# A change to a kernel

A Trainium2 kernel in raw Bass. Each change is traced through the code before it is run; then its result is given, and at the end why.

## The inputs

From the reference program:

~~~python
kernel_name = 'mk_recurrent_d1_jaxref_r4_ee35cf'
_drawn_inputs = setup_inputs
def setup_inputs(seed: int=0):
    np.random.seed(seed)
    _w = jnp.asarray
    def _L0_attn_setup():
        import jax, jax.numpy as jnp
        import numpy as np
        N_HEADS = 16
        ROPE_BASE = 10000.0
        def _rope(x):
            B, L, H, Dh = x.shape
            half = Dh // 2
            inv_freq = 1.0 / ROPE_BASE ** (jnp.arange(0, half, dtype=jnp.float32) / half)
            ang = jnp.arange(L, dtype=jnp.float32)[:, None] * inv_freq[None, :]
            cos = jnp.concatenate([jnp.cos(ang), jnp.cos(ang)], axis=-1).astype(x.dtype)
            sin = jnp.concatenate([jnp.sin(ang), jnp.sin(ang)], axis=-1).astype(x.dtype)
            cos = cos[None, :, None, :]
            sin = sin[None, :, None, :]
            x1, x2 = (x[..., :half], x[..., half:])
            rot = jnp.concatenate([-x2, x1], axis=-1)
            return x * cos + rot * sin
        key = jax.random.key(seed)
        k1, k2, k3 = jax.random.split(key, 3)
        B, L, D = (2, 512, 256)
        x = jax.random.normal(k1, (B, L, D), dtype=jnp.float32)
        w_qkv = jax.random.normal(k2, (3 * D, D), dtype=jnp.float32) * D ** (-0.5)
        w_out = jax.random.normal(k3, (D, D), dtype=jnp.float32) * D ** (-0.5)
        return {'x': x, 'w_qkv': w_qkv, 'w_out': w_out}
    _L0_attn_in = _L0_attn_setup()
    def _L0_ffn_setup():
        import jax, jax.numpy as jnp
        import numpy as np
        B, S, H, E, D = (4, 1024, 256, 8, 64)
        key = jax.random.key(seed)
        k0, k1, k2, k3, k4 = jax.random.split(key, 5)
        scale_h = 1.0 / np.sqrt(H)
        scale_d = 1.0 / np.sqrt(D)
        return {'x': jax.random.normal(k0, (B, S, H), dtype=jnp.float32), 'gate_w': jax.random.normal(k1, (E, H), dtype=jnp.float32) * scale_h, 'wg': jax.random.normal(k2, (E, H, D), dtype=jnp.float32) * scale_h, 'wu': jax.random.normal(k3, (E, H, D), dtype=jnp.float32) * scale_h, 'wd': jax.random.normal(k4, (E, D, H), dtype=jnp.float32) * scale_d}
    _L0_ffn_in = _L0_ffn_setup()
    _d = {'L0_attn_x': _L0_attn_in['x'], 'L0_attn_w_qkv': _L0_attn_in['w_qkv'], 'L0_attn_w_out': _L0_attn_in['w_out'], 'L0_ffn_gate_w': _L0_ffn_in['gate_w'], 'L0_ffn_wg': _L0_ffn_in['wg'], 'L0_ffn_wu': _L0_ffn_in['wu'], 'L0_ffn_wd': _L0_ffn_in['wd']}
    _x0 = _d['L0_attn_x']
    _d['L0_attn_x'] = jax.random.normal(jax.random.fold_in(jax.random.key(seed), 1), (2, 2048, 256), dtype=_x0.dtype)
    del _x0
    return _d
def setup_inputs(seed=0):
    import zlib
    import numpy as np
    out = dict(_drawn_inputs(seed))
    spreads = {}
    factors = {}
    for name, (base, spread) in spreads.items():
        noise = np.random.default_rng([zlib.crc32(name.encode()), seed]).standard_normal(out[name].shape)
        drawn = base * np.exp(spread * noise) if base else spread * noise
        out[name] = jnp.asarray(drawn.astype(out[name].dtype))
    for name, factor in factors.items():
        out[name] = (out[name] * factor).astype(out[name].dtype)
    return out
~~~

## The kernel

This version passes the check below. Parts that the changes do not touch are left out, as marked.

~~~python
import concourse.bass as bass
from concourse import mybir
from contextlib import ExitStack
def layer_kernel(nc, x_in, w_in, wout_in, wg_in, wu_in, wd_in, rope_in, ident_in, rank_in, out):
    F32, BF16 = mybir.dt.float32, mybir.dt.bfloat16
    ALU, ACT, AX = mybir.AluOpType, mybir.ActivationFunctionType, mybir.AxisListType
    B, L, D = 2, 2048, 256
    H, DH = 16, 16
    E, DE = 8, 64
    P = 128
    NT = B * L // P
    GT = 4
    NG = NT // GT
    W = GT * P
    KC = D // P
    NX = 4
    EC = E * DE // P
    QK = 2 * D
    VG = D + E
    NPART = 3
    QPARTS = (0, 0, 0, 1, 1, 1, 2)
    KPARTS = (0, 1, 2, 0, 1, 2, 0)
    KR = DH * len(QPARTS)
    KS = KR + NPART
    NM = NPART * 2 * KC
    HM = NM // 2
    NH = B * H
    KB = L // P
    QT = L // W
    SCALE = DH ** -0.5
    EPS = 1e-5
    STORES = QT + 1
    LOADS = 6
    AHEAD = KB + 3
    x_v = x_in.rearrange("b (t p) d -> p (b t) d", p=P)
    out_v = out.rearrange("b (t p) d -> p (b t) d", p=P)
    ctx = ExitStack()
    with ctx:
        def sb(name, shape, dt=F32):
            return ctx.enter_context(nc.sbuf_tensor(name, shape, dt))
        def sem(name):
            return ctx.enter_context(nc.semaphore(name))
        parts_d = nc.dram_tensor("parts_d", (NPART, 2, B * D, L), BF16, kind="Internal").ap()
        onum_d = nc.dram_tensor("onum_d", (B * D, L), F32, kind="Internal").ap()
        osum_d = nc.dram_tensor("osum_d", (NH, L), F32, kind="Internal").ap()
        orec_d = nc.dram_tensor("orec_d", (NH, L), F32, kind="Internal").ap()
        x_sb = sb("x_sb", [P, NT, D])
        v_sb = sb("v_sb", [P, NT, D])
        gate = sb("gate", [P, NT, D])
        w_sb = sb("w_sb", [P, KC, QK + VG])
        wg_sb = sb("wg_sb", [P, KC, E * DE])
        wu_sb = sb("wu_sb", [P, KC, E * DE])
        wd_sb = sb("wd_sb", [P, EC, D])
        wo_sb = sb("wo_sb", [P, KC, D])
        rope = sb("rope", [P, NT, 3 * DH // 2])
        ident = sb("ident", [P, P])
        ident_b = sb("ident_b", [P, P], BF16)
        rank = sb("rank", [P, E])
        stats = sb("stats", [P, NT, 6])
        mean = sb("mean", [P, NT])
        rstd = sb("rstd", [P, NT])
        tmp = sb("tmp", [P, 4, NT])
        ARENA = 21504
        arena = sb("arena", [P, ARENA])
        at = [0]
        def cut(shape, dt=F32):
            n = 1
            for s in shape:
                n *= s
            words = n * (2 if dt == BF16 else 4) // 4
            flat = arena[:, at[0]:at[0] + words]
            at[0] += words
            assert at[0] <= ARENA
            if dt == BF16:
                flat = flat.bitcast(BF16)
            if len(shape) == 1:
                return flat
            names = "abcd"[:len(shape)]
            return flat.rearrange(f"p ({' '.join(names)}) -> p {' '.join(names)}", **dict(zip(names, shape)))
        xn = [cut([GT, D]) for _ in range(2)]
        xnT = [cut([KC, W]) for _ in range(2)]
        qk_s = [cut([QK]) for _ in range(GT)]
        qk_q = [cut([QK], BF16) for _ in range(GT)]
        ra, rb, rq = cut([QK]), cut([QK]), cut([QK])
        parts = [cut([NPART, QK], BF16) for _ in range(2)]
        pst = cut([NM, W], BF16)
        hid = [cut([W]) for _ in range(2)]
        hid_m = [cut([W]) for _ in range(2)]
        hid_q = [cut([W]) for _ in range(2)]
        inter = cut([EC, W])
        choice = cut([GT, E, DE], BF16)
        logit = cut([GT, E])
# ... lines 93 to 96 left out
        at[0] = 0
# ... lines 98 to 100 left out
        kst = [cut([L], BF16) for _ in range(2)]
        prob = [cut([L]) for _ in range(2)]
        vst = [cut([KB, 32]) for _ in range(2)]
        osb = [cut([W]) for _ in range(2)]
        most = [cut([KB, 2]) for _ in range(2)]
        negm = cut([KB])
        mres = cut([KB])
        mpart = cut([P], BF16)
        mrow = cut([P], BF16)
        at[0] = 0
        sums = cut([NH * L // P])
        onum = cut([KC, L])
        orec = cut([KC, L])
        res = [cut([2, D]) for _ in range(2)]
        ps = ctx.enter_context(nc.psum_tensor("ps", [P, 8, 512], F32))
        def bank_b(i):
            return ps[:, i, :].bitcast(BF16)
        x_loaded = [sem(f"x_loaded{i}") for i in range(NX)]
        weights_loaded = sem("weights_loaded")
        stats_done = sem("stats_done")
        dve_step = sem("dve_step")
        var_ready = sem("var_ready")
# ... lines 123 to 130 left out
        pt_out = sem("pt_out")
# ... lines 132 to 135 left out
        mask_done = sem("mask_done")
# ... lines 137 to 141 left out
        wd_done = sem("wd_done")
# ... lines 143 to 146 left out
        a_reduced = [sem(f"a_reduced{i}") for i in range(2)]
        mpart_ready = sem("mpart_ready")
        mt_done = sem("mt_done")
        mrow_ready = sem("mrow_ready")
        shift_loaded = [sem(f"shift_loaded{i}") for i in range(2)]
        loaded = [sem(f"loaded{i}") for i in range(2)]
        scored = [sem(f"scored{i}") for i in range(2)]
        exp_done = [sem(f"exp_done{i}") for i in range(2)]
        pv_done = [sem(f"pv_done{i}") for i in range(2)]
        v_staged = [sem(f"v_staged{i}") for i in range(2)]
        o_out = [sem(f"o_out{i}") for i in range(2)]
        o_stored = [sem(f"o_stored{i}") for i in range(2)]
        sums_loaded = sem("sums_loaded")
        rec_ready = sem("rec_ready")
        rec_stored = sem("rec_stored")
        end_loaded = sem("end_loaded")
        normed = sem("normed")
        proj_done = sem("proj_done")
        res_ready = [sem(f"res_ready{i}") for i in range(2)]
        res_stored = [sem(f"res_stored{i}") for i in range(2)]
        PSTORES = 16 * NPART * 2
        NW = 8
        NP = NH // 2
        NB2 = KB // 2
        ENDT = KB // 2
        SETUP_STEPS = 8
        from_one = [rope_done, hit_ready, masked, parts_stored, squared, inter_ready, gate_ready, pt_done, qkv_out,
                    pt_out, wd_done, mask_done, *pv_done, *exp_done, *o_out, *o_stored, *a_reduced]
        counters_set = sem("counters_set")
        def past(n):
            return n + 1
        block = ctx.enter_context(nc.Block())
        def stack_loads(eng, head, qstack, kstack, done):
            rows = bass.ds(head * DH, DH)
            for qk, stack, order in ((0, qstack, QPARTS), (1, kstack, KPARTS)):
                for i in range(2):
                    if qk == 0:
                        src = parts_d[order[3 * i], qk, rows, :].unsqueeze(0).to_broadcast([3, DH, L])
                    else:
                        src = parts_d[:, qk, rows, :]
                    eng.dma_start(stack[3 * DH * i:3 * DH * (i + 1), :], src).then_inc(done, 16)
                eng.dma_start(stack[6 * DH:7 * DH, :], parts_d[order[6], qk, rows, :]).then_inc(done, 16)
        @block.sync
        def _(sp):
            n = NT // NX
            for i in range(NX):
                sp.dma_start(x_sb[:, i * n:(i + 1) * n, :], x_v[:, i * n:(i + 1) * n, :]).then_inc(x_loaded[i], 16)
            sp.wait_ge(counters_set, 1)
            for b in range(B):
                with sp.Fori(0, QT) as t:
                    sp.wait_ge(pt_out, past(t * (2 * GT) + (b * QT + 1) * 2 * GT))
                    for m in range(NPART * 2):
                        a, qk = divmod(m, 2)
                        sp.dma_start(parts_d[a, qk, b * D:(b + 1) * D, bass.ds(t * W, W)].rearrange(
                            "(c p) t -> p c t", p=P), pst[:, m * KC:(m + 1) * KC, :]).then_inc(parts_stored, 16)
            sp.wait_ge(parts_stored, past(PSTORES * NG))
            sp.wait_ge(gate_ready, past(2 * NG))
            sp.wait_ge(consts_ready, 2)
            def load_a(head, s):
                stack_loads(sp, head, qa[s], ka[s], a_loaded[s])
            def load(head, s):
                stack_loads(sp, head, qst[s], kst[s], loaded[s])
            def shift(head, s):
                sp.wait_ge(mrow_ready, head + 1)
                sp.dma_start(qst[s][KR:KS, :], mrow[0:NPART * KB, :]).then_inc(shift_loaded[s], 16)
            def store(head, s, pi):
                sp.wait_ge(o_out[s], past(pi + 1))
                for c in range(QT):
                    sp.dma_start(onum_d[bass.ds(head * DH, DH), c * W:(c + 1) * W],
                                 osb[s][32 * c + 1:32 * c + 1 + DH, :]).then_inc(o_stored[s], 16)
                sp.dma_start(osum_d[bass.ds(head, 1), :].rearrange("d (c t) -> (d c) t", c=QT),
                             osb[s][0:P:32, :]).then_inc(o_stored[s], 16)
            for s in range(2):
                load_a(s, s)
            for s in range(2):
                load(s, s)
            sp.wait_ge(a_scored[1], KB)
            load_a(2, 0)
            shift(0, 0)
            def pair(pi):
                for s in range(2):
                    n = pi * 2 + s
                    known = isinstance(n, int)
                    if not known or n + 3 < NH:
                        sp.wait_ge(a_scored[1], n * KB + 2 * KB)
                        load_a(n + 3, 1 - s)
                    if not known or n + 1 < NH:
                        shift(n + 1, 1 - s)
                    if not known or n + 2 < NH:
                        sp.wait_ge(scored[1], n * (2 * KB) + 2 * KB)
                        load(n + 2, s)
                    store(n, s, pi)
            with sp.Fori(0, NP - 2) as pi:
                pair(pi)
            pair(NP - 2)
            pair(NP - 1)
            for s in range(2):
                sp.wait_ge(o_stored[s], past(16 * STORES * NP))
            sp.dma_start(sums, osum_d.rearrange("h (c t) -> (h c) t", t=NH * L // P)).then_inc(sums_loaded, 16)
            sp.wait_ge(rec_ready, 1)
            sp.dma_start(orec_d.rearrange("h (c t) -> (h c) t", t=NH * L // P), sums).then_inc(rec_stored, 16)
            sp.wait_ge(rec_stored, 16)
            def end_load(b):
                for c in range(KC):
                    m = b * KC + c
                    sp.dma_start(onum[:, c, :], onum_d[m * P:(m + 1) * P, :]).then_inc(end_loaded, 16)
                    src = orec_d[m * P // DH:(m + 1) * P // DH, :].unsqueeze(1).to_broadcast([P // DH, DH, L])
                    sp.dma_start(orec[:, c, :], src).then_inc(end_loaded, 16)
            end_load(0)
            sp.wait_ge(proj_done, ENDT)
            end_load(1)
        @block.scalar
        def _(act):
            for dst, src in ((ident, ident_in), (w_sb, w_in), (wg_sb, wg_in), (wu_sb, wu_in), (rope, rope_in),
                             (rank, rank_in), (wd_sb, wd_in), (wo_sb, wout_in)):
                act.dma_start(dst[:], src).then_inc(weights_loaded, 16)
            act.wait_ge(counters_set, 1)
            act.wait_ge(var_ready, 1)
            nc.scalar.activation(tmp[:, 3, :], tmp[:, 2, :], ACT.Sqrt).then_inc(std_ready, 1)
            def xt_copy(n, s):
                for i in range(2):
                    act.wait_ge(xt_done, n * 2 + (i + 1))
                    nc.scalar.copy(xnT[s][:, :, i * 2 * P:(i + 1) * 2 * P],
                                   ps[:, 6 + i, :].rearrange("p (k t) -> p k t", k=KC)).then_inc(xt_out, 1)
            def group(n, s, has_next):
                if True:
                    act.wait_ge(rope_done, past(n * GT))
                    act.wait_ge(hit_ready, past(n))
                for j in range(GT):
                    o = 2 * (j % 2)
                    act.wait_ge(qkv_done, n * GT + (j + 1))
                    nc.scalar.copy(qk_s[j], ps[:, o, :])
                    nc.scalar.activation(qk_q[j], ps[:, o, :], ACT.Square)
                    nc.scalar.copy(v_sb[:, bass.ds(n * GT + j, 1), :], ps[:, o + 1, 0:D].unsqueeze(1))
                    nc.scalar.copy(logit[:, j, :], ps[:, o + 1, D:VG]).then_inc(qkv_out, 1)
                if has_next:
                    xt_copy(n + 1, 1 - s)
                for c in range(EC):
                    act.wait_ge(g_done, n * EC + (c + 1))
                    act.wait_ge(masked, past(n * EC + max(c - 1, 0)))
                    nc.scalar.activation(hid[c % 2], ps[:, 2 * (c % 2), :], ACT.Relu).then_inc(relu_done, 1)
                    for i in range(2):
                        if c == 0 and i == 0:
                            act.wait_ge(parts_stored, past(n * PSTORES))
                        act.wait_ge(pt_done, past((n * GT + c) * 2 + i + 1))
                        nc.scalar.copy(pst[:, i * HM:(i + 1) * HM, c * P:(c + 1) * P],
                                       bank_b(5)[:, 0:HM * P].rearrange("p (m t) -> p m t", m=HM)).then_inc(pt_out, 1)
                        if i == 0:
                            act.wait_ge(masked, past(n * EC + (c + 1)))
                            act.wait_ge(inter_ready, past(n * EC + max(c - 1, 0)))
                            nc.scalar.activation(hid_q[c % 2], hid_m[c % 2], ACT.Square).then_inc(squared, 1)
                for i in range(2):
                    act.wait_ge(wd_done, past(n * 2 + (i + 1)))
                    nc.scalar.activation(gate[:, bass.ds(n * GT + 2 * i, 2), :],
                                         ps[:, 6 + i, :].rearrange("p (t d) -> p t d", d=D),
# ... lines 302 to 308 left out
            with act.Fori(0, NP) as pi:
                for s in range(2):
                    for kb in range(KB):
                        act.wait_ge(pv_done[kb % 2], past(pi * KB + (s * NB2 + kb // 2)))
                        for c in range(QT):
                            act.wait_ge(scored[c % 2], pi * (4 * KB) + (s * 2 * KB + kb * 2 + c // 2 + 1))
                            nc.scalar.activation(prob[kb % 2][:, c * W:(c + 1) * W], ps[:, c % 2, :], ACT.Exp,
                                                 scale=SCALE).then_inc(exp_done[c % 2], 1)
            for b in range(B):
                for i in range(ENDT):
                    n = b * ENDT + i
                    act.wait_ge(res_ready[i % 2], n // 2 + 1)
                    act.dma_start(out_v[:, 2 * n:2 * n + 2, :], res[i % 2]).then_inc(res_stored[i % 2], 16)
            for i in range(2):
                act.wait_ge(res_stored[i], 16 * B * ENDT // 2)
        @block.vector
        def _(dve):
            base, count = [0], [0]
            def link(ins):
                count[0] += 1
                ins.then_inc(dve_step, 1)
                dve.wait_ge(dve_step, base[0] + count[0])
            def memset_ones():
                nc.vector.memset(mpart, 0.0)
                for s in range(2):
                    nc.vector.memset(vst[s], 1.0)
                    nc.vector.memset(kst[s][96:KS, :], 1.0).then_inc(consts_ready, 1)
            dve.wait_ge(counters_set, 1)
            for i in range(NX):
                dve.wait_ge(x_loaded[i], 16)
                with dve.Fori(0, NT // NX) as t:
                    nc.vector.bn_stats(stats[:, bass.ds(t + i * (NT // NX), 1), :],
                                       x_sb[:, bass.ds(t + i * (NT // NX), 1), :]).then_inc(stats_done, 1)
            dve.wait_ge(stats_done, NT)
            link(nc.vector.tensor_tensor(mean[:], stats[:, :, 1], stats[:, :, 4], ALU.add))
# ... lines 344 to 348 left out
            nc.vector.scalar_tensor_tensor(out=tmp[:, 2, :], in0=tmp[:, 0, :], scalar=0.25, in1=tmp[:, 1, :],
                                           op0=ALU.mult, op1=ALU.add).then_inc(var_ready, 1)
            dve.wait_ge(std_ready, 1)
            link(nc.vector.reciprocal(rstd[:], tmp[:, 3, :]))
            dve.wait_ge(weights_loaded, 16 * NW)
            link(nc.vector.tensor_copy(ident_b[:], ident[:]))
            def norm(n, s, first=False):
                if not first:
                    dve.wait_ge(xt_done, n * 2 - 2)
                for j in range(GT):
                    t = bass.ds(n * GT + j, 1)
                    ins = nc.vector.tensor_scalar(xn[s][:, j, :], x_sb[:, t, :], mean[:, t], rstd[:, t],
                                                  ALU.subtract, ALU.mult)
                ins.then_inc(xn_ready, 1)
# ... lines 363 to 387 left out
            def route(n):
                dve.wait_ge(qkv_out, past(n * GT + GT))
                dve.wait_ge(hit_ready, past(n))
                full = [P, GT, E]
                link(nc.vector.tensor_reduce(best, logit, AX.X, ALU.max))
                link(nc.vector.tensor_tensor(hit, logit, best.unsqueeze(2).to_broadcast(full), ALU.is_equal))
                link(nc.vector.tensor_tensor(hit, hit, rank[:].unsqueeze(1).to_broadcast(full), ALU.mult))
                link(nc.vector.tensor_reduce(best, hit, AX.X, ALU.max))
                dve.wait_ge(choice_ready, n)
                nc.vector.tensor_tensor(won, hit, best.unsqueeze(2).to_broadcast(full),
                                        ALU.is_equal).then_inc(hit_ready, 1)
            def expert(n, c):
                m = n * EC + c
                dve.wait_ge(relu_done, m + 1)
                dve.wait_ge(mask_done, past(m + 1))
                dve.wait_ge(squared, past(n * EC + max(c - 1, 0)))
                nc.vector.tensor_tensor(hid_m[c % 2], hid[c % 2], ps[:, 4, :], ALU.mult).then_inc(masked, 1)
                dve.wait_ge(squared, past(m + 1))
                dve.wait_ge(u_done, m + 1)
                if c == 0:
                    dve.wait_ge(wd_done, past(n * 2))
                nc.vector.tensor_tensor(inter[:, c, :], hid_q[c % 2], ps[:, 1 + 2 * (c % 2), :],
                                        ALU.mult).then_inc(inter_ready, 1)
            STEPS = GT * 5 + 4
            def group(n, s, has_next):
                rotate(n, 0)
                if has_next:
                    norm(n + 1, 1 - s)
                rotate(n, 1)
                route(n)
                expert(n, 0)
                rotate(n, 2)
                expert(n, 1)
                rotate(n, 3)
                expert(n, 2)
                expert(n, 3)
# ... lines 424 to 436 left out
            def reduce(t, head_slot, tile):
                for u in range(2):
                    dve.wait_ge(a_scored[u], t + 1)
                    nc.vector.tensor_reduce(most[head_slot][:, tile, u:u + 1], ps[:, 2 + 2 * u:4 + 2 * u, :], AX.XY,
                                            ALU.max).then_inc(a_reduced[u], 1)
            def cut_maxima(head, head_slot):
                for u in range(2):
                    dve.wait_ge(a_reduced[u], past(head * KB + KB))
                link(nc.vector.tensor_reduce(negm, most[head_slot], AX.X, ALU.max, negate=True))
                dve.wait_ge(mt_done, head)
                link(nc.vector.tensor_copy(mpart[:, 0:KB], negm))
                link(nc.vector.tensor_tensor(mres, negm, mpart[:, 0:KB], ALU.subtract))
                link(nc.vector.tensor_copy(mpart[:, KB:2 * KB], mres))
                nc.vector.tensor_tensor(mpart[:, 2 * KB:3 * KB], mres, mpart[:, KB:2 * KB],
                                        ALU.subtract).then_inc(mpart_ready, 1)
            def copy_maxima(head, head_slot, count_before):
                dve.wait_ge(mt_done, head + 1)
                if count_before is not None:
                    dve.wait_ge(shift_loaded[1 - head_slot], count_before)
                nc.vector.tensor_copy(mrow[0:NPART * KB, :],
                                      bank_b(6 + head_slot)[0:NPART * KB, 0:P]).then_inc(mrow_ready, 1)
            base[0], count[0] = SETUP_STEPS + NG * STEPS, 0
            for t in range(AHEAD):
                reduce(t, t // KB, t % KB)
                if t == KB - 1:
                    cut_maxima(0, 0)
            copy_maxima(0, 0, None)
            assert count[0] == 4
            def pair(pi, last_pair):
                for s in range(2):
                    for kb in range(KB):
                        g = pi * (2 * KB) + (s * KB + kb)
                        ahead = kb + AHEAD - KB
                        if not last_pair or (s == 0 and ahead < KB):
                            reduce(g + AHEAD, (s + 1 + ahead // KB) % 2, ahead % KB)
                        if not (last_pair and s == 1):
                            if ahead == KB - 1:
                                cut_maxima(pi * 2 + (s + 1), 1 - s)
                            if ahead == KB:
                                copy_maxima(pi * 2 + (s + 1), 1 - s, (pi + 1) * 16)
                    dve.wait_ge(pv_done[1], past(pi * KB + (s + 1) * NB2))
                    dve.wait_ge(o_stored[s], past(pi * (16 * STORES)))
                    nc.vector.tensor_copy(osb[s], ps[:, 6 + s, :]).then_inc(o_out[s], 1)
            with dve.Fori(0, NP - 1) as pi:
                base[0], count[0] = pi * 8 + (SETUP_STEPS + NG * STEPS + 4), 0
                pair(pi, False)
                assert count[0] == 8
            base[0], count[0] = (NP - 1) * 8 + (SETUP_STEPS + NG * STEPS + 4), 0
            pair(NP - 1, True)
            dve.wait_ge(sums_loaded, 16)
            nc.vector.reciprocal(sums, sums).then_inc(rec_ready, 1)
            base[0], count[0] = base[0] + count[0], 0
            for b in range(B):
                dve.wait_ge(end_loaded, 16 * 2 * KC * (b + 1))
                for i in range(2 * QT):
                    c, t = i % KC, i // KC
                    sl = onum[:, c, t * W:(t + 1) * W]
                    nc.vector.tensor_tensor(sl, sl, orec[:, c, t * W:(t + 1) * W], ALU.mult).then_inc(normed, 1)
                for i in range(ENDT):
                    n = b * ENDT + i
                    dve.wait_ge(proj_done, n + 1)
                    if n >= 2:
                        dve.wait_ge(res_stored[i % 2], 16 * (n // 2))
                    link(nc.vector.tensor_tensor(res[i % 2], ps[:, i % 4, :].rearrange("p (t d) -> p t d", d=D),
                                                 gate[:, 2 * n:2 * n + 2, :], ALU.mult))
                    nc.vector.tensor_tensor(res[i % 2], res[i % 2], x_sb[:, 2 * n:2 * n + 2, :],
                                            ALU.add).then_inc(res_ready[i % 2], 1)
        @block.gpsimd
        def _(pool):
            for counter in from_one:
                pool.sem_inc(counter, 1)
            pool.sem_inc(counters_set, 1)
            with pool.Fori(0, NG) as n:
                pool.wait_ge(hit_ready, past(n + 1))
                pool.wait_ge(mask_done, past(n * EC))
                many = won.unsqueeze(3).to_broadcast([P, GT, E, DE])
                nc.gpsimd.tensor_tensor(choice, many, many, ALU.mult).then_inc(choice_ready, 1)
            def stage(b, j, s, pi):
                pool.wait_ge(o_out[s], past(pi))
                h = j * 2 + s
                pool.wait_ge(consts_ready, 2)
                nc.gpsimd.tensor_copy(vst[s][:, :, 1:1 + DH],
                                      v_sb[:, b * KB:(b + 1) * KB, bass.ds(h * DH, DH)]).then_inc(v_staged[s], 1)
            pool.wait_ge(consts_ready, 2)
            for b in range(B):
                with pool.Fori(0, H // 2) as j:
                    for s in range(2):
                        stage(b, j, s, j + b * (H // 2))
        @block.tensor
        def _(pe):
            pe.wait_ge(counters_set, 1)
            pe.wait_ge(weights_loaded, 16 * NW)
            pe.wait_ge(dve_step, SETUP_STEPS)
            def transpose_x(n, s):
                pe.wait_ge(xn_ready, n + 1)
                for j in range(GT):
                    for k in range(KC):
                        last = nc.tensor.transpose(ps[:, 6 + j // 2, (2 * k + j % 2) * P:(2 * k + j % 2 + 1) * P],
                                                   xn[s][:, j, k * P:(k + 1) * P], ident[:])
                    if j % 2:
                        last.then_inc(xt_done, 1)
            def group(n, s, has_next):
                pe.wait_ge(xt_out, n * 2 + 2)
                for j in range(GT):
                    o = 2 * (j % 2)
                    if j < 2:
                        pe.wait_ge(inter_ready, past(n * EC))
                    else:
                        pe.wait_ge(qkv_out, past(n * GT + j - 1))
# ... lines 546 to 554 left out
                for c in range(EC):
# ... lines 556 to 568 left out
                    for j in range(GT):
                        last = nc.tensor.matmul(ps[:, 4, j * P:(j + 1) * P],
                                                choice[:, j, :, :].rearrange("p e d -> p (e d)")[:, c * P:(c + 1) * P],
                                                ident_b[:], start=True, stop=True)
                    last.then_inc(mask_done, 1)
                    for i in range(2):
                        if i == 0:
                            pe.wait_ge(rope_done, past(m + 1))
                        else:
# ... lines 578 to 580 left out
                            last.then_inc(u_done, 1)
                        pe.wait_ge(pt_out, past(m * 2 + i))
                        for q in range(HM):
                            a, kc = divmod(i * HM + q, 2 * KC)
                            last = nc.tensor.transpose(bank_b(5)[:, q * P:(q + 1) * P],
                                                       parts[c % 2][:, a, kc * P:(kc + 1) * P], ident_b[:])
                        last.then_inc(pt_done, 1)
                pe.wait_ge(inter_ready, past(n * EC + EC))
                if has_next:
                    pe.wait_ge(xt_out, n * 2 + 4)
                for j in range(GT):
# ... lines 592 to 595 left out
                    if j % 2:
                        last.then_inc(wd_done, 1)
            transpose_x(0, 0)
            with pe.Fori(0, NG // 2 - 1) as gp:
# ... lines 600 to 602 left out
            group(NG - 1, 1, False)
            pe.wait_ge(pt_out, past(2 * NT))
            pe.wait_ge(gate_ready, past(2 * NG))
            def score_a(t, head_slot, tile, u):
                pe.wait_ge(a_reduced[u], past(t))
                for c in range(2):
                    last = nc.tensor.matmul(ps[:, 2 + 2 * u + c, :], qa[head_slot][0:KR, tile * P:(tile + 1) * P],
                                            ka[head_slot][0:KR, (2 * u + c) * W:(2 * u + c + 1) * W],
                                            start=True, stop=True)
                last.then_inc(a_scored[u], 1)
            def transpose_maxima(head, head_slot):
                pe.wait_ge(mpart_ready, head + 1)
                nc.tensor.transpose(bank_b(6 + head_slot)[:, 0:P], mpart, ident_b[:]).then_inc(mt_done, 1)
            def score(s, kb, c, n):
                pe.wait_ge(exp_done[c % 2], past(n))
                nc.tensor.matmul(ps[:, c % 2, :], kst[s][0:KS, kb * P:(kb + 1) * P],
                                 qst[s][0:KS, c * W:(c + 1) * W], start=True, stop=True).then_inc(scored[c % 2], 1)
# ... lines 620 to 627 left out
            for c in range(QT):
                score(0, 0, c, c // 2)
            def pair(pi, last_pair):
                for s in range(2):
                    for kb in range(KB):
                        g = pi * (2 * KB) + (s * KB + kb)
                        ahead = kb + AHEAD - KB
                        with_a = not last_pair or (s == 0 and ahead < KB)
                        with_b = not (last_pair and s == 1 and kb == KB - 1)
                        a_slot = (s + 1 + ahead // KB) % 2
                        b_slot = s if kb < KB - 1 else 1 - s
                        used = pi * (4 * KB) + (s * 2 * KB + kb * 2 + 2)
                        if kb == KB - 1 and with_b:
                            pe.wait_ge(loaded[b_slot], (pi + 1 + s) * (16 * LOADS))
                            pe.wait_ge(shift_loaded[b_slot], (pi + 1 + s) * 16)
                        if with_a and ahead % KB == 0:
                            pe.wait_ge(a_loaded[a_slot], (pi + 2) * (16 * LOADS))
                        if with_b:
                            for c in range(2):
                                score(b_slot, (kb + 1) % KB, c, used)
                        if with_a:
                            for u in range(2):
                                score_a(g + AHEAD, a_slot, ahead % KB, u)
                        if with_b:
                            for c in range(2, QT):
                                score(b_slot, (kb + 1) % KB, c, used + 1)
                        if ahead == KB and not (last_pair and s == 1):
                            transpose_maxima(pi * 2 + (s + 1), 1 - s)
                        if kb == 0:
                            pe.wait_ge(v_staged[s], pi + 1)
                            pe.wait_ge(o_out[s], past(pi))
                            pe.wait_ge(mrow_ready, pi * 2 + (s + 1))
                        for i in range(2):
                            pe.wait_ge(exp_done[i], past(used))
                        for c in range(QT):
                            last = nc.tensor.matmul(ps[32 * c:32 * (c + 1), 6 + s, :], vst[s][:, kb, :],
                                                    prob[kb % 2][:, c * W:(c + 1) * W],
                                                    start=(kb == 0), stop=(kb == KB - 1))
                        last.then_inc(pv_done[kb % 2], 1)
            with pe.Fori(0, NP - 1) as pi:
                pair(pi, False)
            pair(NP - 1, True)
            for b in range(B):
                for i in range(ENDT):
                    n = b * ENDT + i
                    pe.wait_ge(normed, b * 2 * QT + KC * (i // 2 + 1))
                    if n >= 4:
                        pe.wait_ge(res_ready[i % 2], n // 2 - 1)
                    for t in range(2):
                        for k in range(KC):
                            last = nc.tensor.matmul(ps[:, i % 4, t * D:(t + 1) * D],
                                                    onum[:, k, (2 * i + t) * P:(2 * i + t + 1) * P], wo_sb[:, k, :],
                                                    start=(k == 0), stop=(k == KC - 1))
                    last.then_inc(proj_done, 1)
def kernel(L0_attn_x, L0_attn_w_qkv, L0_attn_w_out, L0_ffn_gate_w, L0_ffn_wg, L0_ffn_wu, L0_ffn_wd):
    import numpy as np
    import concourse.bacc as bacc
    from concourse import mybir
    from concourse.bass_utils import run_bass_kernel_spmd
    def rows(a):
        return np.ascontiguousarray(a.reshape(-1, 128, a.shape[-1]).transpose(1, 0, 2))
    x = np.ascontiguousarray(L0_attn_x)
    e, d, f = L0_ffn_wg.shape
    length, half = x.shape[1], 8
    inv = np.float32(1.0) / np.float32(10000.0) ** (np.arange(half, dtype=np.float32) / np.float32(half))
    ang = np.arange(length, dtype=np.float32)[:, None] * inv[None, :].astype(np.float32)
    table = np.concatenate([np.cos(ang), np.sin(ang), -np.sin(ang)], axis=-1).astype(np.float32)
    arrays = {
        "x": x,
        "w": rows(np.concatenate([np.asarray(L0_attn_w_qkv), np.asarray(L0_ffn_gate_w)], axis=0).T),
        "wout": rows(np.asarray(L0_attn_w_out).T),
        "wg": rows(np.asarray(L0_ffn_wg).transpose(1, 0, 2).reshape(d, e * f)),
        "wu": rows(np.asarray(L0_ffn_wu).transpose(1, 0, 2).reshape(d, e * f)),
        "wd": rows(np.asarray(L0_ffn_wd).reshape(e * f, d)),
        "rope": np.tile(rows(table), (1, x.shape[0], 1)),
        "ident": np.eye(128, dtype=np.float32),
        "rank": np.tile(np.arange(e, 0, -1, dtype=np.float32), (128, 1)),
    }
    nc = bacc.Bacc("TRN2", target_bir_lowering=False, num_devices=1)
    args, feed = [], {}
    for name, a in arrays.items():
        feed[f"in_{name}"] = a
        args.append(nc.dram_tensor(f"in_{name}", a.shape, mybir.dt.from_np(a.dtype), kind="ExternalInput").ap())
    args.append(nc.dram_tensor("out", x.shape, mybir.dt.float32, kind="ExternalOutput").ap())
    layer_kernel(nc, *args)
    got = run_bass_kernel_spmd(nc, [feed], core_ids=[0])
    return got.results[0]["out"]
~~~

## The check

Each version is built for the chip and then run in the instruction-level simulator with its race detector on. The run must end, and the outputs must be finite and agree with the reference within bounds. A version can fail by a data race, a semaphore race, a deadlock, NaN or inf, wrong values, a read of memory that it has not written, or a refusal by the build. The simulator fills memory that was never written with NaN and refuses most reads of bytes that still belong to an earlier tile.

## Change 1, to the kernel above

~~~diff
--- before.py
+++ after.py
@@ -29,7 +29,8 @@
     QT = L // W
     SCALE = DH ** -0.5
     EPS = 1e-5
-    STORES = QT + 1
+    NC = B * KC
+    CP = NH // 2 // NC
     LOADS = 6
     AHEAD = KB + 3
     x_v = x_in.rearrange("b (t p) d -> p (b t) d", p=P)
@@ -42,15 +43,10 @@
             return ctx.enter_context(nc.semaphore(name))
         parts_d = nc.dram_tensor("parts_d", (NPART, 2, B * D, L), BF16, kind="Internal").ap()
         onum_d = nc.dram_tensor("onum_d", (B * D, L), F32, kind="Internal").ap()
-        osum_d = nc.dram_tensor("osum_d", (NH, L), F32, kind="Internal").ap()
         orec_d = nc.dram_tensor("orec_d", (NH, L), F32, kind="Internal").ap()
         x_sb = sb("x_sb", [P, NT, D])
         v_sb = sb("v_sb", [P, NT, D])
         gate = sb("gate", [P, NT, D])
-        w_sb = sb("w_sb", [P, KC, QK + VG])
-        wg_sb = sb("wg_sb", [P, KC, E * DE])
-        wu_sb = sb("wu_sb", [P, KC, E * DE])
-        wd_sb = sb("wd_sb", [P, EC, D])
         wo_sb = sb("wo_sb", [P, KC, D])
         rope = sb("rope", [P, NT, 3 * DH // 2])
         ident = sb("ident", [P, P])
@@ -60,7 +56,7 @@
         mean = sb("mean", [P, NT])
         rstd = sb("rstd", [P, NT])
         tmp = sb("tmp", [P, 4, NT])
-        ARENA = 21504
+        ARENA = 25104
         arena = sb("arena", [P, ARENA])
         at = [0]
         def cut(shape, dt=F32):
@@ -77,10 +73,13 @@
                 return flat
             names = "abcd"[:len(shape)]
             return flat.rearrange(f"p ({' '.join(names)}) -> p {' '.join(names)}", **dict(zip(names, shape)))
+        w_sb = cut([KC, QK + VG])
+        wg_sb = cut([KC, E * DE])
+        wu_sb = cut([KC, E * DE])
+        wd_sb = cut([EC, D])
         xn = [cut([GT, D]) for _ in range(2)]
         xnT = [cut([KC, W]) for _ in range(2)]
         qk_s = [cut([QK]) for _ in range(GT)]
-        qk_q = [cut([QK], BF16) for _ in range(GT)]
         ra, rb, rq = cut([QK]), cut([QK]), cut([QK])
         parts = [cut([NPART, QK], BF16) for _ in range(2)]
         pst = cut([NM, W], BF16)
@@ -107,10 +106,11 @@
         mres = cut([KB])
         mpart = cut([P], BF16)
         mrow = cut([P], BF16)
+        spread = [cut([L // P]) for _ in range(2)]
+        onum = cut([NC, L])
+        orec = cut([L])
+        assert at[0] <= ARENA
         at[0] = 0
-        sums = cut([NH * L // P])
-        onum = cut([KC, L])
-        orec = cut([KC, L])
         res = [cut([2, D]) for _ in range(2)]
         ps = ctx.enter_context(nc.psum_tensor("ps", [P, 8, 512], F32))
         def bank_b(i):
@@ -156,10 +156,11 @@
         v_staged = [sem(f"v_staged{i}") for i in range(2)]
         o_out = [sem(f"o_out{i}") for i in range(2)]
         o_stored = [sem(f"o_stored{i}") for i in range(2)]
-        sums_loaded = sem("sums_loaded")
-        rec_ready = sem("rec_ready")
-        rec_stored = sem("rec_stored")
-        end_loaded = sem("end_loaded")
+        spread_in = [sem(f"spread_in{i}") for i in range(2)]
+        rec_ready = [sem(f"rec_ready{i}") for i in range(2)]
+        rec_stored = [sem(f"rec_stored{i}") for i in range(2)]
+        chunk_loaded = sem("chunk_loaded")
+        chunk_weighed = sem("chunk_weighed")
         normed = sem("normed")
         proj_done = sem("proj_done")
         res_ready = [sem(f"res_ready{i}") for i in range(2)]
@@ -171,7 +172,8 @@
         ENDT = KB // 2
         SETUP_STEPS = 8
         from_one = [rope_done, hit_ready, masked, parts_stored, squared, inter_ready, gate_ready, pt_done, qkv_out,
-                    pt_out, wd_done, mask_done, *pv_done, *exp_done, *o_out, *o_stored, *a_reduced]
+                    pt_out, wd_done, mask_done, *pv_done, *exp_done, *o_out, *o_stored, *a_reduced,
+                    *spread_in, *rec_stored]
         counters_set = sem("counters_set")
         def past(n):
             return n + 1
@@ -211,11 +213,24 @@
                 sp.dma_start(qst[s][KR:KS, :], mrow[0:NPART * KB, :]).then_inc(shift_loaded[s], 16)
             def store(head, s, pi):
                 sp.wait_ge(o_out[s], past(pi + 1))
+                sp.wait_ge(rec_stored[s], past(pi * 16))
+                sp.dma_start(spread[s], osb[s][0:P:32, :]).then_inc(spread_in[s], 16)
                 for c in range(QT):
                     sp.dma_start(onum_d[bass.ds(head * DH, DH), c * W:(c + 1) * W],
                                  osb[s][32 * c + 1:32 * c + 1 + DH, :]).then_inc(o_stored[s], 16)
-                sp.dma_start(osum_d[bass.ds(head, 1), :].rearrange("d (c t) -> (d c) t", c=QT),
-                             osb[s][0:P:32, :]).then_inc(o_stored[s], 16)
+                sp.wait_ge(rec_ready[s], pi + 1 + s)
+                sp.dma_start(orec_d[bass.ds(head, 1), :].rearrange("h (c t) -> (h c) t", t=L // P),
+                             spread[s]).then_inc(rec_stored[s], 16)
+            def load_chunk(m):
+                if m:
+                    sp.wait_ge(chunk_weighed, m)
+                for s in range(2):
+                    sp.wait_ge(o_stored[s], past(16 * QT * CP * (m + 1)))
+                sp.dma_start(onum[:, m, :], onum_d[m * P:(m + 1) * P, :]).then_inc(chunk_loaded, 16)
+                for s in range(2):
+                    sp.wait_ge(rec_stored[s], past(16 * CP * (m + 1)))
+                src = orec_d[m * P // DH:(m + 1) * P // DH, :].unsqueeze(1).to_broadcast([P // DH, DH, L])
+                sp.dma_start(orec, src).then_inc(chunk_loaded, 16)
             for s in range(2):
                 load_a(s, s)
             for s in range(2):
@@ -236,30 +251,18 @@
                         sp.wait_ge(scored[1], n * (2 * KB) + 2 * KB)
                         load(n + 2, s)
                     store(n, s, pi)
-            with sp.Fori(0, NP - 2) as pi:
-                pair(pi)
-            pair(NP - 2)
-            pair(NP - 1)
-            for s in range(2):
-                sp.wait_ge(o_stored[s], past(16 * STORES * NP))
-            sp.dma_start(sums, osum_d.rearrange("h (c t) -> (h c) t", t=NH * L // P)).then_inc(sums_loaded, 16)
-            sp.wait_ge(rec_ready, 1)
-            sp.dma_start(orec_d.rearrange("h (c t) -> (h c) t", t=NH * L // P), sums).then_inc(rec_stored, 16)
-            sp.wait_ge(rec_stored, 16)
-            def end_load(b):
-                for c in range(KC):
-                    m = b * KC + c
-                    sp.dma_start(onum[:, c, :], onum_d[m * P:(m + 1) * P, :]).then_inc(end_loaded, 16)
-                    src = orec_d[m * P // DH:(m + 1) * P // DH, :].unsqueeze(1).to_broadcast([P // DH, DH, L])
-                    sp.dma_start(orec[:, c, :], src).then_inc(end_loaded, 16)
-            end_load(0)
-            sp.wait_ge(proj_done, ENDT)
-            end_load(1)
+            for m in range(NC):
+                peeled = 2 * (m == NC - 1)
+                with sp.Fori(m * CP, (m + 1) * CP - peeled) as pi:
+                    pair(pi)
+                for pi in range((m + 1) * CP - peeled, (m + 1) * CP):
+                    pair(pi)
+                load_chunk(m)
         @block.scalar
         def _(act):
-            for dst, src in ((ident, ident_in), (w_sb, w_in), (wg_sb, wg_in), (wu_sb, wu_in), (rope, rope_in),
-                             (rank, rank_in), (wd_sb, wd_in), (wo_sb, wout_in)):
-                act.dma_start(dst[:], src).then_inc(weights_loaded, 16)
+            for dst, src in ((ident[:], ident_in), (w_sb, w_in), (wg_sb, wg_in), (wu_sb, wu_in), (rope[:], rope_in),
+                             (rank[:], rank_in), (wd_sb, wd_in), (wo_sb[:], wout_in)):
+                act.dma_start(dst, src).then_inc(weights_loaded, 16)
             act.wait_ge(counters_set, 1)
             act.wait_ge(var_ready, 1)
             nc.scalar.activation(tmp[:, 3, :], tmp[:, 2, :], ACT.Sqrt).then_inc(std_ready, 1)
@@ -276,7 +279,6 @@
                     o = 2 * (j % 2)
                     act.wait_ge(qkv_done, n * GT + (j + 1))
                     nc.scalar.copy(qk_s[j], ps[:, o, :])
-                    nc.scalar.activation(qk_q[j], ps[:, o, :], ACT.Square)
                     nc.scalar.copy(v_sb[:, bass.ds(n * GT + j, 1), :], ps[:, o + 1, 0:D].unsqueeze(1))
                     nc.scalar.copy(logit[:, j, :], ps[:, o + 1, D:VG]).then_inc(qkv_out, 1)
                 if has_next:
@@ -330,6 +332,7 @@
                 dve.wait_ge(dve_step, base[0] + count[0])
             def memset_ones():
                 nc.vector.memset(mpart, 0.0)
+                nc.vector.memset(spread[1], 1.0)
                 for s in range(2):
                     nc.vector.memset(vst[s], 1.0)
                     nc.vector.memset(kst[s][96:KS, :], 1.0).then_inc(consts_ready, 1)
@@ -462,11 +465,16 @@
                     cut_maxima(0, 0)
             copy_maxima(0, 0, None)
             assert count[0] == 4
+            def invert(s, n):
+                dve.wait_ge(spread_in[s], past(n * 16))
+                nc.vector.reciprocal(spread[s], spread[s]).then_inc(rec_ready[s], 1)
             def pair(pi, last_pair):
                 for s in range(2):
                     for kb in range(KB):
                         g = pi * (2 * KB) + (s * KB + kb)
                         ahead = kb + AHEAD - KB
+                        if kb == 4:
+                            invert(1 - s, pi + s)
                         if not last_pair or (s == 0 and ahead < KB):
                             reduce(g + AHEAD, (s + 1 + ahead // KB) % 2, ahead % KB)
                         if not (last_pair and s == 1):
@@ -475,7 +483,8 @@
                             if ahead == KB:
                                 copy_maxima(pi * 2 + (s + 1), 1 - s, (pi + 1) * 16)
                     dve.wait_ge(pv_done[1], past(pi * KB + (s + 1) * NB2))
-                    dve.wait_ge(o_stored[s], past(pi * (16 * STORES)))
+                    dve.wait_ge(spread_in[s], past(pi * 16))
+                    dve.wait_ge(o_stored[s], past(pi * (16 * QT)))
                     nc.vector.tensor_copy(osb[s], ps[:, 6 + s, :]).then_inc(o_out[s], 1)
             with dve.Fori(0, NP - 1) as pi:
                 base[0], count[0] = pi * 8 + (SETUP_STEPS + NG * STEPS + 4), 0
@@ -483,15 +492,14 @@
                 assert count[0] == 8
             base[0], count[0] = (NP - 1) * 8 + (SETUP_STEPS + NG * STEPS + 4), 0
             pair(NP - 1, True)
-            dve.wait_ge(sums_loaded, 16)
-            nc.vector.reciprocal(sums, sums).then_inc(rec_ready, 1)
+            invert(1, NP)
             base[0], count[0] = base[0] + count[0], 0
             for b in range(B):
-                dve.wait_ge(end_loaded, 16 * 2 * KC * (b + 1))
-                for i in range(2 * QT):
-                    c, t = i % KC, i // KC
-                    sl = onum[:, c, t * W:(t + 1) * W]
-                    nc.vector.tensor_tensor(sl, sl, orec[:, c, t * W:(t + 1) * W], ALU.mult).then_inc(normed, 1)
+                if b == B - 1:
+                    dve.wait_ge(chunk_loaded, 16 * 2 * NC)
+                    for t in range(QT):
+                        sl = onum[:, NC - 1, t * W:(t + 1) * W]
+                        nc.vector.tensor_tensor(sl, sl, orec[:, t * W:(t + 1) * W], ALU.mult).then_inc(normed, 1)
                 for i in range(ENDT):
                     n = b * ENDT + i
                     dve.wait_ge(proj_done, n + 1)
@@ -517,11 +525,17 @@
                 pool.wait_ge(consts_ready, 2)
                 nc.gpsimd.tensor_copy(vst[s][:, :, 1:1 + DH],
                                       v_sb[:, b * KB:(b + 1) * KB, bass.ds(h * DH, DH)]).then_inc(v_staged[s], 1)
+            def weigh(m):
+                pool.wait_ge(chunk_loaded, 16 * 2 * (m + 1))
+                nc.gpsimd.tensor_tensor(onum[:, m, :], onum[:, m, :], orec, ALU.mult).then_inc(chunk_weighed, 1)
             pool.wait_ge(consts_ready, 2)
-            for b in range(B):
-                with pool.Fori(0, H // 2) as j:
+            for m in range(NC):
+                b, first = divmod(m * CP, H // 2)
+                with pool.Fori(first, first + CP) as j:
                     for s in range(2):
                         stage(b, j, s, j + b * (H // 2))
+                if m:
+                    weigh(m - 1)
         @block.tensor
         def _(pe):
             pe.wait_ge(counters_set, 1)
@@ -670,13 +684,17 @@
             for b in range(B):
                 for i in range(ENDT):
                     n = b * ENDT + i
-                    pe.wait_ge(normed, b * 2 * QT + KC * (i // 2 + 1))
+                    if i == 0:
+                        pe.wait_ge(chunk_weighed, min(KC * (b + 1), NC - 1))
+                        pe.wait_ge(a_reduced[0], past(NH * KB))
+                    if b == B - 1:
+                        pe.wait_ge(normed, i // 2 + 1)
                     if n >= 4:
                         pe.wait_ge(res_ready[i % 2], n // 2 - 1)
                     for t in range(2):
                         for k in range(KC):
                             last = nc.tensor.matmul(ps[:, i % 4, t * D:(t + 1) * D],
-                                                    onum[:, k, (2 * i + t) * P:(2 * i + t + 1) * P], wo_sb[:, k, :],
+                                                    onum[:, b * KC + k, (2 * i + t) * P:(2 * i + t + 1) * P], wo_sb[:, k, :],
                                                     start=(k == 0), stop=(k == KC - 1))
                     last.then_inc(proj_done, 1)
 def kernel(L0_attn_x, L0_attn_w_qkv, L0_attn_w_out, L0_ffn_gate_w, L0_ffn_wg, L0_ffn_wu, L0_ffn_wd):
~~~

### Trace

1. Diff in order.
 - Constants: `STORES` goes; `NC`=2·2=4, `CP`=32//2//4=4.
 - `osum_d` goes; `w_sb`, `wg_sb`, `wu_sb`, `wd_sb` move into the arena; `ARENA` becomes 25104; `qk_q` goes.
 - Attention layout gains `spread`, `onum` [4, 2048], `orec` [2048]; `res` restarts at word 0.
 - Semaphores: `spread_in`, `rec_ready`, `rec_stored` (pairs), `chunk_loaded`, `chunk_weighed`; `spread_in` and `rec_stored` join `from_one`.
 - Sync: `store` rewritten, `load_chunk` added, pair loop cut in four.
 - Scalar: weight destinations as APs, one Square removed.
 - Vector: memset of `spread[1]`, `invert`, new waits, tail normalises only the last chunk.
 - Gpsimd: `weigh`, stage loop cut in four. Tensor: new tail waits and chunk index.

2. Does the arena fit? First layout in words: weights 1552+1024+1024+1024=4624; `xn` to 6672; `xnT` to 8720; `qk_s` to 10768; `ra, rb, rq` to 12304; `parts` to 13840; `pst` to 16912; `hid`, `hid_m`, `hid_q` to 19984; `inter` to 22032; `choice` to 23056; `logit` to 23088; then unseen buffers. The old arena held all this less 4624 plus 1024 for `qk_q`, within 21504. Growth is 3600, and 21504+3600=25104. In whole SBUF, 4624 words left and 3600 were added, so the total shrinks.

3. Second layout: the unseen lines should be `qa`, `ka`, `qst`, as bf16 pairs of 2048 words each. Then `kst` 6144–8192, `prob` to 12288, `vst` to 13312, `osb` to 14336, `most` to 14400, `negm`/`mres` to 14432, `mpart`/`mrow` to 14560, `spread` to 14592, `onum` to 22784, `orec` to 24832. Fits.

4. Which live data do the new overlaps meet? `qa`/`ka`/`qst` now cover the weights. Sync loads them after `gate_ready, past(2 * NG)`; the gate activations follow `wd_done`, the last use of weights on the in-order tensor queue. Closed. The `memset_ones` targets now fall on `xn`/`xnT` (`kst`), `parts` (`vst`) and `pst` (`mpart`, `spread[1]`). The call site is left out. Formerly `vst` at 12288–13312 lay in the old `pst` (10240–13312), so the passing order already had to put these memsets after the pst stores. Those follow the final `pt_out`, whose last transposes follow every `xnT` and `parts` read: the u matmuls come before `last.then_inc(u_done, 1)`, which precedes the second transpose set. Only wd matmuls remain, reading `inter` and `wd_sb`, which no memset touches.

5. Is `qk_q` read elsewhere? No printed line reads it. `rotate` is left out, so this cannot be checked there.

6. Are the DMA shapes legal? `sp.dma_start(spread[s], osb[s][0:P:32, :])` copies [4,512] into [128,16], 2048 elements each. The passing `shift` copies [48,128] into three rows of 2048 in SBUF, the same kind of reshaping, and the partitions sit in dim 0 on both sides, as the Trainium skill's DMA page requires. Flat order puts token 16p+t at [p,t], and the `orec_d` view `(h c) t` with t=16 reads it back the same way.

7. `rec_ready` counts. At pi=0, s=0, kb=4 vector runs `invert(1, 0)`, waiting `spread_in[1]`≥1, already set. It reads `spread[1]`, filled by the memset; many `link` waits lie between. `rec_ready[1]`=1. At s=1, `invert(0, 1)` waits `spread_in[0]`≥17, the first load, so unset `spread[0]` is never read. Sync waits `pi + 1 + s`: slot 0 needs 1, slot 1 needs 2, skipping the dummy. Middle pi=7: 8 and 9. Last: slot 0 gets 16 from sixteen pairs; slot 1 gets 16 plus `invert(1, NP)` = 17, and 15+1+1=17. Agrees.

8. Can the dummy reciprocal collide with the first load of `spread[1]`? That load waits `o_out[1]`≥2, from a copy later on the FIFO vector queue. Closed. Reloading: `rec_stored[s], past(pi * 16)` stands before the load. Overwriting `osb[s]`: both `spread_in[s]` and `o_stored[s]` (64 per pair) are waited at full counts.

9. Does sync blocking on `rec_ready` deadlock? In store(n), it needs vector at head n+1, kb=4. Up to there vector reduces tiles of head n+2 (tiles 3 to 7); its `load_a` was issued in iteration n−1. Tensor needs `loaded` and `shift` for head n+1: the load came in iteration n−1, `shift(n+1)` before store(n). `copy_maxima` happens at kb=13, after the release. At n=29, vector at head 30 uses head 31, loaded when n=28. At n=31 the tail `invert` releases. No cycle.

10. Loop cuts: sync runs pi 0–3, 4–7, 8–11, then 12–13 looped and 14–15 peeled; loop n reaches 27, so n+3=30 is valid, and Python guards cover the peeled ones. Pool: divmod(m·4, 8) gives (0,0), (0,4), (1,0), (1,4), so pi=j+8b is 0–15.

11. Chunks. `load_chunk(0)` waits `o_stored`≥257 and `rec_stored`≥65 in both slots: exactly four pairs, heads 0–7, rows 0–127. `load_chunk(m)` waits `chunk_weighed`≥m before overwriting `orec`. Pool weighs chunk 0 after staging pair 7, which needs only pair 6 copied; sync asks after pair 7. Chunk 3 asks for 3, and `weigh(2)` runs after pair 15 is staged. Each weigh awaits all 32(m+1), and no later chunk can raise the count early because it waits on the weigh. No cycle, no ambiguous wait.

12. Onum/orec overlap `pst`, `hid`, `inter`, `choice`, `logit` of the first phase, dead before pair 3's stores: `pst` through sync's wait for `parts_stored`, the others through `gate_ready`. `weigh` is an SBUF fp32 multiply, legal on gpsimd.

13. Tail PSUM: projection writes banks 0–3. Banks 0,1: the last `exp_done` wait is past(1024), all exponentials. Banks 2,3: `a_reduced[0], past(NH * KB)`, i.e. 513 after 512 reduces. Banks 6,7 are untouched, so the final `osb` copy is clear.

14. Tail data: b=0 needs chunks 0,1 and waits `chunk_weighed`≥2; b=1 waits 3 plus `normed`≥i//2+1. Tile i covers columns 256i to 256i+255, within slice i//2. Vector makes the four slices after `chunk_loaded`≥128, before its b=1 `proj_done` waits, so no cycle. `res` at words 0–1024 overlies `qa[0]`; its first write follows `proj_done`, after all score reads.

15. Forecast: no fault was found. The riskiest new access is the reciprocal in place on `spread`, between two DMAs; `dve.wait_ge(spread_in[s], past(n * 16))` and sync's `rec_ready[s], pi + 1 + s` close it. The residual doubt is the unseen `rotate` and memset site. It should pass.

Verdict before the run: it passes the check (chance of passing: 87 in 100).

### Result

The version passed the check.

## Why change 1 passed

A near version failed with a semaphore race:

~~~text
SemaphoreRace: SP (I-1004) increments semaphore 161:chunk_loaded from 96 to 112 and is not ordered after Pool (I-3665)'s wait for it >= 96, which can be met by SP (I-753) (incremented it to 96) and also by this update: on hardware the wait may pass after either.
~~~

From that version to this one:

~~~diff
--- before.py
+++ after.py
@@ -223,4 +223,6 @@
                              spread[s]).then_inc(rec_stored[s], 16)
             def load_chunk(m):
+                if m:
+                    sp.wait_ge(chunk_weighed, m)
                 for s in range(2):
                     sp.wait_ge(o_stored[s], past(16 * QT * CP * (m + 1)))
@@ -228,6 +230,4 @@
                 for s in range(2):
                     sp.wait_ge(rec_stored[s], past(16 * CP * (m + 1)))
-                if m:
-                    sp.wait_ge(chunk_weighed, m)
                 src = orec_d[m * P // DH:(m + 1) * P // DH, :].unsqueeze(1).to_broadcast([P // DH, DH, L])
                 sp.dma_start(orec, src).then_inc(chunk_loaded, 16)
~~~

The version holds because `load_chunk` now begins with `sp.wait_ge(chunk_weighed, m)`, ahead of both DMAs that raise `chunk_loaded`.

`weigh(2)` waits `16 * 2 * (m + 1)` = 96, reached only when both loads of chunks 0, 1 and 2 have added 16 each. It then raises `chunk_weighed` to 3, which `load_chunk(3)` needs before its first increment. So no later load can meet that wait.

In the near version the same wait stood lower, between the `onum` load and the `orec` load. It still kept `orec` from being overwritten under the multiply, but the `onum` load had already been issued. The message names exactly this: I-1004 takes `chunk_loaded` from 96 to 112, unordered after Pool I-3665's wait for 96, which I-753 was meant to meet. By their values these are likely chunk 3's `onum` load and chunk 2's `orec` load.

The deciding rule comes from the message: an increment that could also meet a wait must be ordered after it or after the increments that the wait counted. The Trainium skill's DMA page supports it: when in-flight DMAs share one semaphore, a later DMA's early engine completions can fill the count before the earlier data has landed. What the near version does on a chip is not run.

The trace in hindsight. The forecast was right. Step 11 decided it: "no later chunk can raise the count early because it waits on the weigh" is the property the near version lacked.

Step 9 has one false count: "(tiles 3 to 7)". `invert` stands before `reduce` in the trip `kb == 4`, so only trips 0 to 3 precede it, giving tiles 3 to 6 of head n+2. The absence of a cycle still follows.

Step 4's list of memset targets misses one overlap. On the layouts of steps 2 and 3, `vst` begins at word 12288 and `rq` ends at 12304, so `vst[0]` also covers the last 16 words of `rq`, and no printed line uses `rq`.

Step 15 ranks the `spread` reciprocal as riskiest; the near version shows `chunk_loaded` broke instead.

Steps 3, 4, 5 and 14 lean on left-out lines: the `qa`, `ka`, `qst` layout, the call site of `memset_ones`, and `rotate`. The pass settles these doubts for the simulator only.

To carry over. When several chunk loads add to one counting semaphore, check that the consumer's wait for chunk m, or every increment that it counts, is ordered before the first increment of chunk m+1, not merely before the write that reuses the shared buffer.
